# A change to a kernel

A Trainium2 kernel in raw Bass. Each change is traced through the code before it is run; then its result is given, and at the end why.

## The inputs

From the reference program:

~~~python
kernel_name = 'mk_decoder_preln_d1_seqx_r4_6ab490'
~~~

The reference program's inputs, by name, type and shape:

~~~text
x: float32 [8, 256, 512]
ctx_2048: float32 [8, 256, 512]
L0_attn_w_qkv: float32 [1536, 512]
L0_attn_w_out: float32 [512, 512]
L0_xattn_encoding: float32 [2, 1, 1, 512, 16]
L0_xattn_Wq: float32 [256, 256]
L0_xattn_bq: float32 [256]
L0_xattn_Wk: float32 [256, 256]
L0_xattn_bk: float32 [256]
L0_xattn_Wv: float32 [256, 256]
L0_xattn_bv: float32 [256]
L0_xattn_Wm: float32 [256, 256]
L0_xattn_bm: float32 [256]
L0_ffn_Wg: float32 [16, 512]
L0_ffn_W1: float32 [16, 352, 512]
L0_ffn_W3: float32 [16, 352, 512]
L0_ffn_W2: float32 [16, 512, 352]
L0_ffn_Ws1: float32 [704, 512]
L0_ffn_Ws3: float32 [704, 512]
L0_ffn_Ws2: float32 [512, 704]
~~~

## The kernel

This version passes the check below. Parts that the changes do not touch are left out, as marked.

~~~python
import numpy as np
import concourse.bass as bass
from concourse import mybir
from contextlib import ExitStack
P = 128
B, S, D = 8, 256, 512
T = B * S
NT = T // P
H = 16
G = 512
DC = D // P
HD = D // H
CH = S
CC = CH // P
XHD = CH // H
E, GR, EG = 16, 4, 4
# ... lines 17 to 19 left out
I = 352
IC = (I + P - 1) // P
IP = IC * P
I_ROWS = [min(P, I - c * P) for c in range(IC)]
EW = 2 * DC * I
WC = EW + IC * D
# ... lines 26 to 28 left out
TILES = 2 * ((MAX_TILES + 1) // 2) + 4
# ... lines 30 to 35 left out
MASKED = -1e30
M_CLAMP = 60000.0
PRODUCTS = ((0, 0), (0, 1), (1, 0))
QB, PB, PR = 96, 96, 97
# ... lines 40 to 46 left out
class Chain:
    def __init__(self, engine, sem, per_round=0, turn=0):
        self.engine, self.sem, self.n = engine, sem, 0
        self.base = per_round * turn
    def __call__(self, instruction):
        instruction.then_inc(self.sem, 1)
        self.n += 1
        return self.base + self.n
    def then_wait(self, instruction):
        self.engine.wait_ge(self.sem, self(instruction))
def split_product(nc, out, lhs, rhs, chunks):
    last = None
    for c in range(chunks):
        for n, (a, b) in enumerate(PRODUCTS):
# ... lines 61 to 72 stand in the diff
        pairs = sb("pair", [P, 4, 2, D], F16) if rows is None else None
        pair = (lambda t: pairs[:, t % 4, :, :]) if rows is None else (lambda t: rows[:, t, :, :])
        turned = ctx.enter_context(nc.psum_tensor(f"{name}_turned", [P, 4, 2, DC, P], F16))
        loaded = [sem(f"loaded{q}") for q in range(4)]
        dve_chain, moments_ready, std_ready = sem("dve_chain"), sem("moments_ready"), sem("std_ready")
        norm_ready, high_ready, low_ready = sem("norm_ready"), sem("high_ready"), sem("low_ready")
        turn_ready, stored = sem("turn_ready"), sem("stored")
        block = ctx.enter_context(nc.Block())
        quarter = lambda a, q: a[:, 4 * q:4 * q + 4]
        @block.sync
        def _(sp):
            if source is not None:
                for q in range(4):
                    sp.dma_start(x_sb[:, 4 * q:4 * q + 4, :],
                                 source[4 * q:4 * q + 4].rearrange("t p d -> p t d")).then_inc(loaded[q], 16)
        before(block)
        @block.vector
        def _(dve):
            link = Chain(dve, dve_chain)
# ... lines 92 to 103 stand in the diff
                dve.wait_ge(std_ready, q + 1)
                link.then_wait(nc.vector.reciprocal(quarter(rstd, q), quarter(std, q)))
            def normalise(t):
                if t >= 4:
                    dve.wait_ge(low_ready, t - 3)
                nc.vector.tensor_scalar(norm[:, t % 4, :], x_sb[:, t, :], moments[:, t, 0:1], rstd[:, t:t + 1],
                                        ALU.subtract, ALU.mult).then_inc(norm_ready, 1)
            def low_part(t):
                dve.wait_ge(high_ready, t + 1)
                nc.vector.tensor_tensor(pair(t)[:, 1, :], norm[:, t % 4, :], pair(t)[:, 0, :],
                                        ALU.subtract).then_inc(low_ready, 1)
            measure(0)
# ... lines 116 to 130 left out
        def _(act):
            def root(q):
                act.wait_ge(moments_ready, q + 1)
                nc.scalar.activation(quarter(std, q), quarter(std, q), ACT.Sqrt).then_inc(std_ready, 1)
            def keep(t):
                act.wait_ge(turn_ready, t + 1)
                nc.scalar.activation(
                    xn[:, :, :, t * P:(t + 1) * P].rearrange("p h c n -> p (h c) n"),
                    turned[:, t % 4, :, :, :].rearrange("p h c n -> p (h c) n"), ACT.Copy).then_inc(stored, 1)
            root(0)
            for t in range(NT):
                act.wait_ge(norm_ready, t + 1)
                if t >= 4 and rows is None:
                    act.wait_ge(turn_ready, t - 3)
                nc.scalar.activation(pair(t)[:, 0, :], norm[:, t % 4, :], ACT.Copy).then_inc(high_ready, 1)
                if t + 2 < NT and (t + 2) % 4 == 0:
                    root((t + 2) // 4)
                if t >= 2:
                    keep(t - 2)
            keep(NT - 2)
            keep(NT - 1)
        @block.tensor
        def _(pe):
            for t in range(NT):
                pe.wait_ge(low_ready, t + 1)
                if t >= 4:
                    pe.wait_ge(stored, t - 3)
                for h in range(2):
                    for c in range(DC):
# ... lines 160 to 166 stand in the diff
        self.loaded = [ctx.enter_context(nc.semaphore(f"split_loaded{n}")) for n in range(DC + 1)]
# ... lines 168 to 195 stand in the diff
    SCALE = float(HD) ** -0.5
    with ExitStack() as ctx:
        sb = lambda n, s, d: ctx.enter_context(nc.sbuf_tensor(f"sa_{n}", s, d))
        pb = lambda n, s, d: ctx.enter_context(nc.psum_tensor(f"sa_{n}", s, d))
        sem = lambda n: ctx.enter_context(nc.semaphore(f"sa_{n}"))
        w = sb("w", [P, 2, DC, 3 * D], F16)
        wo = sb("wo", [P, 2, DC, D], F16)
        xn = sb("xn", [P, 2, DC, T], F16)
        zeros = sb("zeros", [P, 2 * D], F16)
        identb = sb("identb", [P, P], BF16)
        mask4 = sb("mask4", [P, 4, P], BF16)
        mask2 = sb("mask2", [P, 2, 2, P], BF16)
        maskt = sb("maskt", [P, 3, P], BF16)
        with ExitStack() as raws:
            raw = raws.enter_context(nc.sbuf_tensor("sa_raw", [P, DC, 3 * D], F32))
            rawo = raws.enter_context(nc.sbuf_tensor("sa_rawo", [P, DC, D], F32))
            jobs = [(wqkv_dram.rearrange("(c p) e -> p c e", p=P)[:, c], raw[:, c, :],
# ... lines 213 to 219 stand in the diff
        v = sb("v", [P, 4, D], F32)
        ones = sb("ones", [P, HD], F32)
        mx = sb("mx", [P, 4, H], F32)
# ... lines 223 to 228 left out
        yt = sb("yt", [P, 2, DC, G], F16)
        scratch = nc.dram_tensor("sa_scratch", (2, 2 * D, G), F16).ap()
        proj = pb("proj", [P, 2, G], F32)
# ... lines 232 to 238 stand in the diff
        st_done, exp_done, pv_done, norm_done = sem("st_done"), sem("exp_done"), sem("pv_done"), sem("norm_done")
        y_high, y_low, dve_chain = sem("y_high"), sem("y_low"), sem("dve_chain")
        UNITS, SCORES, PAIRS = 16, 24, 16
# ... lines 242 to 268 stand in the diff
            with pe.Fori(0, T // G) as g:
                def unit(u, lhs, rhs):
                    pe.wait_ge(proj_free, UNITS * g + u + 1)
                    split_product(nc, proj[:, u % 2, :], lhs, rhs, DC).then_inc(proj_done, 1)
                for u in range(2 * DC):
                    unit(u, lambda a, c: w[:, a, c, u * P:(u + 1) * P], lambda b, c: xn[:, b, c, bass.ds(g * G, G)])
                for t in range(4):
                    unit(2 * DC + t, lambda a, c: xn[:, a, c, bass.ds(g * G + t * P, P)],
# ... lines 277 to 279 left out
                for bb in range(2):
                    for hq in range(4):
                        for part in range(3):
# ... lines 283 to 287 left out
                            mask = mask2[:, :, :, :].rearrange("p a b c -> p (a b c)") if part \
                                else mask4[:, :, :].rearrange("p a c -> p (a c)")
                            nc.tensor.matmul(bank, identb[:, :], mask, start=True, stop=False, skip_group_check=True)
                            for k in range(heads):
                                h = 4 * hq + (2 * (part - 1) if part else 0) + k
                                last = nc.tensor.matmul(bank[:, k * keys:(k + 1) * keys],
                                                        qs[0:QB, h, q0:q0 + P],
                                                        ks[0:QB, h, bb * S:bb * S + keys],
# ... lines 296 to 301 stand in the diff
                for t in range(4):
                    last = nc.tensor.transpose(mtp[:, t * P:(t + 1) * P], nm[:, t, :], ident[:, :])
                last.then_inc(mt_done, 1)
                def transposed_scores(p):
# ... lines 306 to 308 left out
                    for i in range(2):
                        h, bank = 4 * hq + 2 * jj + i, sc[:, 2 * (p % 2) + i, :]
                        k0 = bb * S
                        nc.tensor.matmul(bank[:, 0:3 * P], identb[:, :], maskt[:, :, :].rearrange("p a c -> p (a c)"),
                                         start=True, stop=False, skip_group_check=True)
                        nc.tensor.matmul(bank[:, 0:S], ks[0:PR, h, k0:k0 + P], qs[0:PR, h, k0:k0 + S],
# ... lines 315 to 350 left out
        def _(dve):
            dve.sem_inc(proj_free, 2)
            dve.sem_inc(norm_done, 1)
            with dve.Fori(0, T // G) as g:
                link = Chain(dve, dve_chain, DVE_LINKS, g)
# ... lines 356 to 376 left out
                link.then_wait(nc.vector.tensor_scalar(nmf[:, :, :], mx[:, :, :], -1.0, M_CLAMP, ALU.mult, ALU.min))
                nc.vector.tensor_scalar(nm[:, :, :], nmf[:, :, :], -M_CLAMP, None, ALU.max).then_inc(neg_ready, 1)
                for hq in range(4):
# ... lines 380 to 383 left out
                    link.then_wait(nc.vector.reciprocal(rden[:, :], sums))
# ... lines 385 to 393 left out
        def _(act):
            with act.Fori(0, T // G) as g:
                for u in range(2 * DC):
                    act.wait_ge(proj_done, UNITS * g + u + 1)
                    nc.scalar.activation(qk[:, 0, u, :], proj[:, u % 2, :], ACT.Copy).then_inc(high_ready, 1)
                act.wait_ge(mt_done, g + 1)
                nc.scalar.activation(mt[:, :], pv[0:H, 0:G // 2].bitcast(F16), ACT.Copy).then_inc(mt_ready, 1)
                def high(hq):
                    act.wait_ge(norm_done, 4 * g + hq + 2)
                    nc.scalar.activation(yt[:, 0, hq, :], yf[:, hq % 2, :], ACT.Copy).then_inc(y_high, 1)
                for p in range(PAIRS):
                    act.wait_ge(st_done, PAIRS * g + p + 1)
                    if p >= 4:
                        act.wait_ge(pv_done, 8 * g + p // 2 - 1)
                    nc.scalar.activation(pt[:, p % 4, :, 0:3 * P], sc[:, 2 * (p % 2):2 * (p % 2) + 2, 0:3 * P],
                                         ACT.Exp, scale=SCALE).then_inc(exp_done, 1)
                    if p % 4 == 3 and p > 3:
                        high(p // 4 - 1)
# ... lines 412 to 417 stand in the diff
                    nc.gpsimd.tensor_tensor(yt[:, 1, hq, :], yf[:, hq % 2, :], yt[:, 0, hq, :],
                                            ALU.subtract).then_inc(y_low, 1)
            pool.wait_ge(cleared, 16 * (CLEARS + 1) * T // G)
        @block.sync
        def _(sp):
            with sp.Fori(0, T // G) as g:
                for side in range(2):
# ... lines 425 to 429 left out
                    tile, parts = (ks, (0, 1, 0)) if side else (qs, (0, 0, 1))
                    for r, part in enumerate(parts):
# ... lines 432 to 443 left out
                sp.dma_start(qs[PB:PR, :, :], mt[:, :]).then_inc(row_loaded, 16)
def row_moments(nc, name, x_sb, mean, rstd, beside):
    with ExitStack() as ctx:
        sb = lambda n, s, d: ctx.enter_context(nc.sbuf_tensor(f"{name}_{n}", s, d))
        sem = lambda n: ctx.enter_context(nc.semaphore(f"{name}_{n}"))
        stats = sb("stats", [P, NT, 6], F32)
        moments = sb("moments", [P, NT, 2], F32)
        std = sb("std", [P, NT], F32)
        dve_chain, moments_ready, std_ready = sem("dve_chain"), sem("moments_ready"), sem("std_ready")
        block = ctx.enter_context(nc.Block())
        beside(block)
        @block.vector
        def _(dve):
            link = Chain(dve, dve_chain)
            for t in range(NT):
                link(nc.vector.bn_stats(stats[:, t, :], x_sb[:, t, :]))
            dve.wait_ge(dve_chain, NT)
            for t in range(NT):
                link(nc.vector.bn_aggr(moments[:, t, :], stats[:, t, :]))
            dve.wait_ge(dve_chain, 2 * NT)
            nc.vector.tensor_scalar(std[:, :], moments[:, :, 1], EPS, None, ALU.add).then_inc(moments_ready, 1)
            link(nc.vector.tensor_copy(mean[:, :], moments[:, :, 0]))
            dve.wait_ge(std_ready, 1)
            nc.vector.reciprocal(rstd[:, :], std[:, :])
        @block.scalar
# ... lines 469 to 475 stand in the diff
    FIRST_PIECE = 4
    WP = 2 * NP
# ... lines 478 to 480 left out
    before = {}
    for t in range(-2, B + 1):
        for what, ahead, k in USERS:
            if 0 <= t + ahead < B:
                before[what, t + ahead, k] = len(before)
    with ExitStack() as ctx:
        sb = lambda n, s, d: ctx.enter_context(nc.sbuf_tensor(f"ca_{n}", s, d))
        pb = lambda n, s, d: ctx.enter_context(nc.psum_tensor(f"ca_{n}", s, d))
        sem = lambda n: ctx.enter_context(nc.semaphore(f"ca_{n}"))
        w = sb("w", [P, 2, 3, CC, CH], F16)
        wm = sb("wm", [P, 2, 4, CH], F16)
        mean = sb("mean", [P, NT], F32)
        rstd = sb("rstd", [P, NT], F32)
        with ExitStack() as raws:
            raw = raws.enter_context(nc.sbuf_tensor("ca_raw", [P, 3, CC, CH], F32))
# ... lines 496 to 502 stand in the diff
        cx = sb("cx", [P, 2, 2, CC, G], F16)
        wraw = sb("wraw", [P, 3, IC * D // 2], F32)
# ... lines 505 to 509 left out
        bm = sb("bm", [P, CC], F32)
        bv = sb("bv", [P, H, XHD], F32)
# ... lines 512 to 516 left out
        ks = sb("ks", [P, SLOTS, PAIRS, G], F16)
# ... lines 518 to 523 left out
        pt = sb("pt", [P, 8, G], F32)
        turned = sb("turned", [P, G // 32, 32], F32)
        rden = sb("rden", [P, G // 32], F32)
# ... lines 527 to 532 stand in the diff
        st = pb("st", [P, RING, G], F32)
        pv = pb("pv", [P, G], F32)
        loads, made, signed = sem("loads"), sem("made"), sem("signed")
        filled, emptied = sem("filled"), sem("emptied")
        swapped, rolled, rotated = sem("swapped"), sem("rolled"), sem("rotated")
        high_ready, low_ready = sem("high_ready"), sem("low_ready")
# ... lines 539 to 545 left out
        y_high, y_low, dve_chain = sem("y_high"), sem("y_low"), sem("dve_chain")
# ... lines 547 to 549 left out
        with nc.Block() as block:
            @block.sync
            def _(sp):
                for f in range(2):
                    for j in range(8):
                        sp.dma_start(freq[j * XHD:(j + 1) * XHD, f, :], enc_dram[f]).then_inc(loads, 16)
                sp.dma_start(bqk[:, :], b_dram).then_inc(loads, 16)
                sp.dma_start(bm[:, :], bm_dram).then_inc(loads, 16)
                sp.dma_start(bv[:, :, :].rearrange("p h d -> p (h d)"), bv_dram).then_inc(loads, 16)
                sp.wait_ge(loads, 16 * 19)
            @block.gpsimd
            def _(pool):
                nc.gpsimd.memset(identh[:, :], 0.0).then_inc(made, 1)
                nc.gpsimd.memset(va[:, :, :, :, :], 1.0).then_inc(signed, 1)
                nc.gpsimd.memset(quot[:, :, :], 0.0).then_inc(signed, 1)
                pool.wait_ge(made, 1)
                nc.gpsimd.affine_select(out=identh[:, :], in_=identh[:, :], compare_op=ALU.not_equal, fill=1.0,
                                        base=0, pattern=[[-1, P]], channel_multiplier=1).then_inc(signed, 1)
                nc.gpsimd.iota(signi[:, :], pattern=[[0, 1]], base=0, channel_multiplier=1).then_inc(made, 1)
            @block.vector
            def _(dve):
                one_pair = float(np.array([1, 1], np.float16).view(np.float32)[0])
                nc.vector.memset(ks[:, :, :, :].rearrange("p s h n -> p (s h n)").bitcast(F32), one_pair
                                 ).then_inc(signed, 1)
                dve.wait_ge(made, 2)
                nc.vector.tensor_scalar(signi[:, :], signi[:, :], 1, None, ALU.bitwise_and).then_inc(made, 1)
                dve.wait_ge(made, 3)
                nc.vector.tensor_scalar(sign[:, :], signi[:, :], 2.0, -1.0, ALU.mult, ALU.add).then_inc(made, 1)
                dve.wait_ge(made, 4)
                dve.wait_ge(loads, 16 * 19)
                nc.vector.tensor_scalar(freq[:, 1, :], freq[:, 1, :], sign[:, 0:1], None, ALU.mult).then_inc(made, 1)
        block = ctx.enter_context(nc.Block())
# ... lines 582 to 585 left out
        def _(pe):
# ... lines 587 to 616 left out
            def score(c, qd, k):
                m, pair, qt = 4 * (QUADS * c + qd) + k, 2 * (qd // 4) + k // 2, qd % 4
# ... lines 619 to 622 left out
                rows = slice(64 * (k % 2), 64 * (k % 2) + ROWS)
                nc.tensor.matmul(sc[:, m % RING, :], qs[rows, c % SLOTS, pair, qt * P:(qt + 1) * P],
                                 ks[rows, c % SLOTS, pair, :], start=True, stop=True).then_inc(score_done[k % 2], 1)
            def transposed_score(b, qd, k):
                m, pair, kt = 4 * (QUADS * b + qd) + k, 2 * (qd // 4) + k // 2, qd % 4
# ... lines 628 to 632 left out
                rows = slice(64 * a, 64 * a + ROWS + 1)
# ... lines 634 to 648 left out
            def turn(t, attend, maxima, projects, pairs, ends):
# ... lines 650 to 672 left out
        def _(dve):
            link = Chain(dve, dve_chain)
            def normalise(j, c):
                nc.vector.tensor_scalar(norm[:, j, :], x_sb[:, 2 * c + j, :], mean[:, 2 * c + j:2 * c + j + 1],
                                        rstd[:, 2 * c + j:2 * c + j + 1], ALU.subtract, ALU.mult).then_inc(norm_ready, 1)
            for j in range(CC):
                normalise(j, 0)
            def swap(u, e):
                dve.wait_ge(emptied, before["project", e, u] + 1)
# ... lines 682 to 696 left out
            def clamp(g, c, negated):
                dve.wait_ge(dve_chain, negated)
# ... lines 699 to 705 left out
            def divide(hq, b, inverted):
                dve.wait_ge(dve_chain, inverted)
                return link(nc.vector.tensor_tensor(
                    quot[:, :, 0:XHD], turned[:, :, 0:XHD],
                    rden[:, :].rearrange("p (a o) -> p a o", o=1).to_broadcast([P, G // 32, XHD]), ALU.mult))
            def turn_back(hq, b, divided):
                dve.wait_ge(dve_chain, divided)
# ... lines 713 to 715 left out
            def keep_values(kt, c):
                dve.wait_ge(filled, before["values", c, kt] + 1)
                nc.vector.tensor_tensor(va[:, c % 2, kt, :, 0:XHD], proj[:, 0:CH].rearrange("p (h d) -> p h d", h=H),
                                        bv[:, :, :], ALU.add).then_inc(emptied, 1)
            def residual(oc, b):
# ... lines 721 to 729 stand in the diff
                    hq, of, to = (g, b, c) if qd else (3, b - 1, b)
                    if maxima:
                        maximum(c, qd, 0)
# ... lines 733 to 765 left out
        def _(act):
            def split_piece(m):
# ... lines 768 to 771 left out
                nc.scalar.activation(wpair[:, m % 2, 0, 0:n], wraw[:, m % 3, 0:n], ACT.Copy).then_inc(w_high, 1)
# ... lines 773 to 808 left out
            def turn(t, attend, maxima, projects, pairs, ends):
# ... lines 810 to 838 left out
        def _(pool):
# ... lines 840 to 865 left out
            def turn(t, attend, maxima, projects, pairs, ends):
# ... lines 867 to 885 left out
        def _(sp):
# ... lines 887 to 913 left out
            def load_rows(g, c):
                sp.wait_ge(emptied, before["maxima", c, g] + 1)
# ... lines 916 to 921 left out
            def turn(t, attend, maxima, projects, pairs, ends):
# ... lines 923 to 940 left out
            turns(turn)
            for k in range(2):
                sp.wait_ge(w_stored[k], 16 * (WP // 2))
class SharedExpert:
# ... lines 945 to 947 left out
    def __init__(self, nc, ctx, name, expert, xn, we_dram, sems, turn, beside):
        self.nc, self.xn, self.turn = nc, xn, turn
        self.units, self.tiles = turn * self.HIDDEN, turn * NT
# ... lines 951 to 957 stand in the diff
        self.down = pair[:, :, EW:WC].rearrange("p h (c d) -> p h c d", c=IC)
        self.gate = sb("gate", [P, 2, G], F32)
# ... lines 960 to 964 left out
        (self.ab_done, self.lin_done, self.h_high, self.y_done, self.added, self.pool_product,
         self.dve_product, self.low_ready) = sems
        self.by_pool = 0 if turn else self.BY_POOL
    @staticmethod
    def semaphores(nc, ctx):
        return [ctx.enter_context(nc.semaphore(f"sh_{n}"))
# ... lines 971 to 979 left out
    def tensor(self, pe, between=lambda g: None):
# ... lines 981 to 983 left out
        def hidden(g):
            for c in range(IC):
                rows = I_ROWS[c]
# ... lines 987 to 1006 left out
    def scalar(self, act):
        nc = self.nc
        for n in range(self.HIDDEN):
            g, c, rows, k = n // IC, n % IC, I_ROWS[n % IC], n % 2
# ... lines 1011 to 1014 left out
            nc.scalar.activation(self.lin[0:rows, k, :], self.ab[0:rows, k, 1, :], ACT.Copy).then_inc(self.lin_done, 1)
# ... lines 1016 to 1020 left out
    def product(self, engine, compute, n):
        rows, k = I_ROWS[n % IC], n % 2
# ... lines 1023 to 1025 left out
        compute.tensor_tensor(self.hf[0:rows, k, :], self.gate[0:rows, k, :], self.lin[0:rows, k, :],
                              ALU.mult).then_inc(self.pool_product if n < self.by_pool else self.dve_product, 1)
    def low_part(self, engine, compute, n):
        g, c, rows, k = n // IC, n % IC, I_ROWS[n % IC], n % 2
        engine.wait_ge(self.h_high, self.units + n + 1)
        compute.tensor_tensor(self.ht[0:rows, g % 2, 1, c, :], self.hf[0:rows, k, :],
                              self.ht[0:rows, g % 2, 0, c, :], ALU.subtract).then_inc(self.low_ready, 1)
    def add(self, dve, x_sb, tile):
# ... lines 1034 to 1040 stand in the diff
        sem = lambda n: ctx.enter_context(nc.semaphore(f"ro_{n}"))
        raw = sb("raw", [P, DC, E], F32)
# ... lines 1043 to 1049 stand in the diff
        lg = sb("lg", [P, NT, E], F32)
        s = sb("s", [P, NT, E], F32)
        col = sb("col", [P, NT], F32)
# ... lines 1053 to 1056 left out
        before = sb("before", [P, E, E], BF16)
        earlier = sb("earlier", [P, P], BF16)
# ... lines 1059 to 1066 left out
        base = sb("base", [P, E], F32)
        ones = sb("ones", [P, E], F32)
# ... lines 1069 to 1075 left out
        made, logits_ready, shifted, exped, chain = (
            sem("made"), sem("logits_ready"), sem("shifted"), sem("exped"), sem("chain"))
        masks_ready, placed, routed, sent = sem("masks_ready"), sem("placed"), sem("routed"), sem("sent")
        block = ctx.enter_context(nc.Block())
        @block.sync
        def _(sp):
            for dram, pair, loaded in first_pairs:
                sp.dma_start(pair, dram).then_inc(loaded, 16)
        @block.gpsimd
        def _(pool):
            nc.gpsimd.memset(before[:, :, :], 1.0).then_inc(made, 1)
            nc.gpsimd.memset(earlier[:, :], 1.0).then_inc(made, 1)
            nc.gpsimd.memset(every[:, :], 1.0).then_inc(made, 1)
            nc.gpsimd.iota(tile_no[:, :], pattern=[[1, TILES]], base=0, channel_multiplier=0,
                           allow_small_or_imprecise_dtypes=True).then_inc(made, 1)
            pool.wait_ge(made, 4)
            nc.gpsimd.affine_select(out=before[:, :, :], in_=before[:, :, :], compare_op=ALU.is_gt, fill=0.0,
                                    base=0, pattern=[[1, E], [-1, E]], channel_multiplier=0).then_inc(made, 1)
            nc.gpsimd.affine_select(out=earlier[:, :], in_=earlier[:, :], compare_op=ALU.is_gt, fill=0.0,
                                    base=0, pattern=[[1, P]], channel_multiplier=-1).then_inc(made, 1)
# ... lines 1096 to 1106 left out
        def _(pe):
            for t in range(NT):
                last = split_product(nc, logits[:, t, :], lambda a, c: xn[:, a, c, t * P:(t + 1) * P],
                                     lambda b, c: wg[:, b, c, :], DC)
            last.then_inc(logits_ready, 1)
            def between(g):
                pe.wait_ge(masks_ready, 1)
                flat = chosen16[:, :, :].rearrange("p t e -> p (t e)")
                at = bass.ds(((g + 1) >> 1) & 1, 1)
                nc.tensor.matmul(spots[:, at, 0, :, :].rearrange("p o t e -> p (o t e)"), earlier[:, :], flat,
                                 start=True, stop=True)
                nc.tensor.matmul(spots[:, at, 1, :, :].rearrange("p o t e -> p (o t e)"), every[:, :], flat,
                                 start=True, stop=True).then_inc(placed, 1)
            shared.tensor(pe, between)
        @block.vector
        def _(dve):
            link = Chain(dve, chain)
# ... lines 1124 to 1208 left out
        def _(act):
            act.wait_ge(shifted, 1)
            nc.scalar.activation(s[:, :, :], lg[:, :, :], ACT.Exp).then_inc(exped, 1)
            shared.scalar(act)
def routed_experts(nc, ident, route, we_dram, w, pairs_loaded, slot_rows, slot_outs, jobs):
    SHARES, LOADS = 16, 4
    with ExitStack() as ctx:
        sb = lambda n, s, d: ctx.enter_context(nc.sbuf_tensor(f"re_{n}", s, d))
        pb = lambda n, s, d: ctx.enter_context(nc.psum_tensor(f"re_{n}", s, d))
        sem = lambda n: ctx.enter_context(nc.semaphore(f"re_{n}"))
# ... lines 1219 to 1239 left out
        block = ctx.enter_context(nc.Block())
# ... lines 1241 to 1243 left out
        def _(sp):
            tiles = slot_rows.rearrange("(t p) n -> t p n", p=P)
            def turn_rows(s, tile):
                sp.dma_start_transpose(xt[:, s, :, :], tiles[bass.ds(tile, 1)].rearrange("o p n -> (o p) n")
                                       ).then_inc(x_loaded[s], 16)
            for s in range(2):
                turn_rows(s, s)
            n = turns(sp)
            with sp.Fori(0, n) as i:
                for s in range(2):
                    sp.wait_ge(ab_done, 2 * i + s + 1)
                    sp.sem_inc(slot_free, 1)
                    turn_rows(s, 2 * i + 2 + s)
        @block.gpsimd
        def _(pool):
# ... lines 1259 to 1270 left out
            for e in range(2, E):
                done = pool.value_load(route["ends"][0:1, e - 2:e - 1], min_val=0, max_val=TILES)
# ... lines 1273 to 1298 left out
        def _(pe):
# ... lines 1300 to 1335 left out
            with pe.Fori(0, n) as i:
                owners = pe.value_load(route["owners"][0:1, bass.ds(2 * i, 1)], min_val=0, max_val=OWNER ** 3 - 1)
                at = [slot_of(owners, d) for d in range(3)]
                arrived = [arrival_of(owners, d) for d in (1, 2)]
# ... lines 1340 to 1346 left out
        def _(act):
            def gated(s, tile):
                act.wait_ge(a_done, tile + 1)
                nc.scalar.activation(gate[:, s, :], ab[:, s, 0, 0:I], ACT.Silu).then_inc(gate_ready, 1)
                act.wait_ge(h_ready, tile + 2)
                nc.scalar.activation(hp[:, s, 0, :], hf[:, s, :], ACT.Copy).then_inc(h_high, 1)
            n = turns(act)
            gated(0, 0)
            with act.Fori(0, n) as i:
                for s in range(2):
                    tile = 2 * i + s
                    gated(1 - s, tile + 1)
                    act.wait_ge(ys_ready, tile + 3)
                    act.dma_start(slot_outs.rearrange("(t p) n -> t p n", p=P)[tile], ys[:, s, :]
                                  ).then_inc(y_stored[s], 16)
# ... lines 1362 to 1391 left out
def combine_and_share(nc, sems, x_sb, xn, route, we_dram, slot_outs, out_dram, routed):
    RING = 8
    with ExitStack() as ctx:
        sb = lambda n, s, d: ctx.enter_context(nc.sbuf_tensor(f"co_{n}", s, d))
        sem = lambda n: ctx.enter_context(nc.semaphore(f"co_{n}"))
# ... lines 1397 to 1401 left out
        block = ctx.enter_context(nc.Block())
        @block.gpsimd
        def _(pool):
            for m, (t, k) in enumerate(fetches):
                if m >= RING:
                    pool.wait_ge(used, m - RING + 1)
                nc.gpsimd.indirect_dma_start(
                    out=yg[:, m % RING, :], out_offset=None, in_=slot_outs,
                    in_offset=bass.IndirectOffsetOnAxis(ap=route["index"][:, t, k:k + 1], axis=0)
                ).then_inc(fetched[m % RING], 16)
        @block.tensor
        def _(pe):
            shared.tensor(pe)
        @block.scalar
        def _(act):
            shared.scalar(act)
        @block.vector
        def _(dve):
            def combine(count):
                for m in order[:count]:
                    t, k = fetches[m]
                    dve.wait_ge(fetched[m % RING], 16 * (m // RING + 1))
                    nc.vector.scalar_tensor_tensor(x_sb[:, t, :], yg[:, m % RING, :], route["weight"][:, t, k:k + 1],
                                                   x_sb[:, t, :], ALU.mult, ALU.add).then_inc(used, 1)
                    dve.wait_ge(used, m + 1)
                del order[:count]
            order = list(range(len(fetches)))
            for g in range(shared.ROUNDS + 1):
                for n in range(g * IC, min(g * IC + IC, shared.HIDDEN)):
                    shared.product(dve, nc.vector, n)
                    combine(2)
                    shared.low_part(dve, nc.vector, n)
                    combine(2)
                if g >= 1:
                    for t in range(4 * g - 4, 4 * g):
                        dve.wait_ge(used, len(fetches) - len(order))
                        shared.add(dve, x_sb, t)
                        dve.wait_ge(shared.added, shared.tiles + t + 3)
                        combine(1)
            combine(len(order))
        @block.sync
        def _(sp):
            for t in range(0, NT, 4):
                sp.wait_ge(used, TOPK * (t + 4))
                sp.wait_ge(shared.added, shared.tiles + t + 6)
                sp.dma_start(out_dram[t:t + 4].rearrange("t p d -> p t d"), x_sb[:, t:t + 4, :]).then_inc(stored, 16)
            sp.wait_ge(stored, 16 * (NT // 4))
def decoder_block(nc, a):
# ... lines 1450 to 1455 stand in the diff
        cleared = ctx.enter_context(nc.semaphore("cleared"))
        we_pairs = nc.dram_tensor("we_pairs", (2, P, 2, WC), F16).ap()
        slot_rows = nc.dram_tensor("slot_rows", (TILES * P, 2 * D), F16).ap()
        slot_outs = nc.dram_tensor("slot_outs", (TILES * P, D), F32).ap()
        with nc.Block() as block:
            @block.gpsimd
            def _(pool):
                nc.gpsimd.memset(ident[:, :], 0.0).then_inc(made, 1)
                pool.wait_ge(made, 1)
# ... lines 1465 to 1471 stand in the diff
            sems = SharedExpert.semaphores(nc, ffn)
            route = {
# ... lines 1474 to 1477 left out
                "pairs": sf("fx_pairs", [1, 1], I32),
            }
# ... lines 1480 to 1486 stand in the diff
def laid_out(inputs):
    get = lambda k: np.asarray(inputs[k])
    heads = lambda m: m.reshape(XHD, H, *m.shape[1:]).swapaxes(0, 1).reshape(CH, *m.shape[1:])
    pad = lambda m, axis: np.concatenate(
        [m, np.zeros([IP - I if n == axis else s for n, s in enumerate(m.shape)], m.dtype)], axis)
    wx = np.stack([heads(get(f"L0_xattn_W{s}")).T for s in "qkv"])
    bx = np.concatenate([heads(get(f"L0_xattn_b{s}")).reshape(CC, P) for s in "qk"]).T
    wm = np.zeros((4, P, CH), np.float32)
    order = [2 * g + j // 2 + H // 2 * (1 - j % 2) for g in range(4) for j in range(4)]
    wm.reshape(4, 4, 2, XHD, CH)[:, :, 0] = heads(get("L0_xattn_Wm").T).reshape(H, XHD, CH)[order].reshape(4, 4, XHD, CH)
    both = lambda routed, shared: np.concatenate([routed, shared.reshape(SH, I, D)])
    up = np.stack([both(get(f"L0_ffn_W{n}"), get(f"L0_ffn_Ws{n}")) for n in (1, 3)], 1)
    up = up.reshape(EA, 2, I, DC, P).transpose(0, 4, 3, 1, 2).reshape(EA, P, EW)
# ... lines 1500 to 1528 left out
~~~

## The check

Each version is built for the chip and then run in the instruction-level simulator with its race detector on. The run must end, and the outputs must be finite and agree with the reference within bounds. A version can fail by a data race, a semaphore race, a deadlock, NaN or inf, wrong values, a read of memory that it has not written, or a refusal by the build. The simulator fills memory that was never written with NaN and refuses most reads of bytes that still belong to an earlier tile.

## Change 1, to the kernel above

~~~diff
--- before.py
+++ after.py
@@ -61,12 +61,12 @@
             last = nc.tensor.matmul(out, lhs(a, c), rhs(b, c), start=(c == 0 and n == 0),
                                     stop=(c == chunks - 1 and n == len(PRODUCTS) - 1))
     return last
-def layer_norm(nc, name, x_sb, xn, ident, rows=None, source=None, before=lambda block: None, after=lambda block: None):
+def layer_norm(nc, name, x_sb, xn, ident, rows=None, source=None, before=lambda block: None, moments=None, measured=0):
     with ExitStack() as ctx:
         sb = lambda n, s, d: ctx.enter_context(nc.sbuf_tensor(f"{name}_{n}", s, d))
         sem = lambda n: ctx.enter_context(nc.semaphore(f"{name}_{n}"))
         stats = sb("stats", [P, NT, 6], F32)
-        moments = sb("moments", [P, NT, 2], F32)
+        moments = sb("moments", [P, NT, 2], F32) if moments is None else moments
         std = sb("std", [P, NT], F32)
         rstd = sb("rstd", [P, NT], F32)
         norm = sb("norm", [P, 4, D], F32)
@@ -92,12 +92,15 @@
             def measure(q):
                 if source is not None:
                     dve.wait_ge(loaded[q], 16)
-                for t in range(4 * q, 4 * q + 4):
-                    measured = link(nc.vector.bn_stats(stats[:, t, :], x_sb[:, t, :]))
-                dve.wait_ge(dve_chain, measured)
-                for t in range(4 * q, 4 * q + 4):
-                    gathered = link(nc.vector.bn_aggr(moments[:, t, :], stats[:, t, :]))
-                dve.wait_ge(dve_chain, gathered)
+                left = range(max(measured, 4 * q), 4 * q + 4)
+                for t in left:
+                    link(nc.vector.bn_stats(stats[:, t, :], x_sb[:, t, :]))
+                if left:
+                    dve.wait_ge(dve_chain, link.n)
+                for t in left:
+                    link(nc.vector.bn_aggr(moments[:, t, :], stats[:, t, :]))
+                if left:
+                    dve.wait_ge(dve_chain, link.n)
                 nc.vector.tensor_scalar(quarter(std, q), moments[:, 4 * q:4 * q + 4, 1], EPS, None, ALU.add
                                         ).then_inc(moments_ready, 1)
             def invert(q):
@@ -160,7 +163,6 @@
                         last = nc.tensor.transpose(turned[:, t % 4, h, c, :],
                                                    pair(t)[:, h, c * P:(c + 1) * P], ident[:, :])
                 last.then_inc(turn_ready, 1)
-        after(block)
 class WeightSplit:
     def __init__(self, nc, ctx):
         self.nc = nc
@@ -168,28 +170,29 @@
         self.high_ready = ctx.enter_context(nc.semaphore("split_high_ready"))
         self.low_ready = ctx.enter_context(nc.semaphore("split_low_ready"))
         self.loads, self.done = [0] * (DC + 1), 0
-    def __call__(self, jobs, block=None):
-        if block is None:
-            with self.nc.Block() as block:
-                return self(jobs, block)
+    def __call__(self, jobs, block, casts_by):
         for n in range(len(jobs)):
             self.loads[n] += 16
-        self.programs(block, jobs, list(self.loads), self.done)
+        self.programs(block, jobs, list(self.loads), self.done, casts_by)
         self.done += len(jobs)
-    def programs(self, block, jobs, arrived, done):
+    def programs(self, block, jobs, arrived, done, casts_by):
         nc, loaded, high_ready, low_ready = self.nc, self.loaded, self.high_ready, self.low_ready
         @block.sync
         def _(sp):
             for n, (dram, raw, _pair) in enumerate(jobs):
                 sp.dma_start(raw, dram).then_inc(loaded[n], 16)
-        @block.scalar
-        def _(act):
-            for n, (_dram, raw, pair) in enumerate(jobs):
-                act.wait_ge(loaded[n], arrived[n])
-                nc.scalar.activation(pair[0], raw, ACT.Copy).then_inc(high_ready, 1)
+        if casts_by == "scalar":
+            @block.scalar
+            def _(act):
+                for n, (_dram, raw, pair) in enumerate(jobs):
+                    act.wait_ge(loaded[n], arrived[n])
+                    nc.scalar.activation(pair[0], raw, ACT.Copy).then_inc(high_ready, 1)
         @block.gpsimd
         def _(pool):
             for n, (_dram, raw, pair) in enumerate(jobs):
+                if casts_by == "gpsimd":
+                    pool.wait_ge(loaded[n], arrived[n])
+                    nc.gpsimd.tensor_copy(pair[0], raw).then_inc(high_ready, 1)
                 pool.wait_ge(high_ready, done + n + 1)
                 nc.gpsimd.tensor_tensor(pair[1], raw, pair[0], ALU.subtract).then_inc(low_ready, 1)
 def self_attention(nc, split, x_sb, ident, x_dram, wqkv_dram, wout_dram, slot_rows, slot_outs, cleared):
@@ -213,7 +216,30 @@
                      (w[:, 0, c, :], w[:, 1, c, :])) for c in range(DC)]
             jobs.append((wout_dram.rearrange("(c p) e -> p c e", p=P), rawo[:, :, :],
                          (wo[:, 0], wo[:, 1])))
-            layer_norm(nc, "sa_ln", x_sb, xn, ident, source=x_dram, before=lambda block: split(jobs, block))
+            made, made_f = sem("made"), sem("made_f")
+            def constants(block):
+                @block.gpsimd
+                def _(pool):
+                    nc.gpsimd.memset(mask4[:, :, :], 0.0).then_inc(made, 1)
+                    nc.gpsimd.memset(mask2[:, :, :, :], 0.0).then_inc(made, 1)
+                    nc.gpsimd.memset(maskt[:, :, :], 0.0).then_inc(made, 1)
+                    nc.gpsimd.memset(identb[:, :], 0.0).then_inc(made, 1)
+                    nc.gpsimd.memset(zeros[:, :], 0.0).then_inc(made_f, 1)
+                    pool.wait_ge(made, 4)
+                    nc.gpsimd.affine_select(out=mask4[:, :, :], in_=mask4[:, :, :], compare_op=ALU.is_ge, fill=MASKED,
+                                            base=0, pattern=[[0, 4], [-1, P]], channel_multiplier=1).then_inc(made_f, 1)
+                    nc.gpsimd.affine_select(out=mask2[:, :, 1, :], in_=mask2[:, :, 1, :], compare_op=ALU.is_ge,
+                                            fill=MASKED, base=0, pattern=[[0, 2], [-1, P]], channel_multiplier=1
+                                            ).then_inc(made_f, 1)
+                    nc.gpsimd.affine_select(out=maskt[:, 0:3:2, :], in_=maskt[:, 0:3:2, :], compare_op=ALU.is_ge,
+                                            fill=MASKED, base=0, pattern=[[0, 2], [1, P]], channel_multiplier=-1
+                                            ).then_inc(made_f, 1)
+                    nc.gpsimd.affine_select(out=identb[:, :], in_=identb[:, :], compare_op=ALU.not_equal, fill=1.0,
+                                            base=0, pattern=[[-1, P]], channel_multiplier=1).then_inc(made_f, 1)
+            def beside(block):
+                constants(block)
+                split(jobs, block, "gpsimd")
+            layer_norm(nc, "sa_ln", x_sb, xn, ident, source=x_dram, before=beside)
         qk = sb("qk", [P, 2, 2 * DC, G], F16)
         qs = sb("qs", [P, H, G], F16)
         ks = sb("ks", [P, H, G], F16)
@@ -232,7 +258,7 @@
         sc = pb("sc", [P, 4, G], F32)
         pv = pb("pv", [P, G], F32)
         den = pb("den", [P, G], F32)
-        made, made_f = sem("made"), sem("made_f")
+        ones_made = sem("ones_made")
         proj_done, proj_free, high_ready = sem("proj_done"), sem("proj_free"), sem("high_ready")
         spilled, stacked, maxed, score_done = sem("spilled"), sem("stacked"), sem("maxed"), sem("score_done")
         neg_ready, mt_done, mt_ready, row_loaded = sem("neg_ready"), sem("mt_done"), sem("mt_ready"), sem("row_loaded")
@@ -242,27 +268,6 @@
         def weighed(hq):
             return (proj[:, 0, :], proj[:, 1, :]) if hq % 2 else (pv[:, :], den[:, :])
         DVE_LINKS = 5
-        with nc.Block() as block:
-            @block.gpsimd
-            def _(pool):
-                nc.gpsimd.memset(mask4[:, :, :], 0.0).then_inc(made, 1)
-                nc.gpsimd.memset(mask2[:, :, :, :], 0.0).then_inc(made, 1)
-                nc.gpsimd.memset(maskt[:, :, :], 0.0).then_inc(made, 1)
-                nc.gpsimd.memset(identb[:, :], 0.0).then_inc(made, 1)
-                nc.gpsimd.memset(ones[:, :], 1.0).then_inc(made_f, 1)
-                nc.gpsimd.memset(zeros[:, :], 0.0).then_inc(made_f, 1)
-                pool.wait_ge(made, 4)
-                nc.gpsimd.affine_select(out=mask4[:, :, :], in_=mask4[:, :, :], compare_op=ALU.is_ge, fill=MASKED,
-                                        base=0, pattern=[[0, 4], [-1, P]], channel_multiplier=1).then_inc(made_f, 1)
-                nc.gpsimd.affine_select(out=mask2[:, :, 1, :], in_=mask2[:, :, 1, :], compare_op=ALU.is_ge, fill=MASKED,
-                                        base=0, pattern=[[0, 2], [-1, P]], channel_multiplier=1).then_inc(made_f, 1)
-                nc.gpsimd.affine_select(out=maskt[:, 0:3:2, :], in_=maskt[:, 0:3:2, :], compare_op=ALU.is_ge, fill=MASKED,
-                                        base=0, pattern=[[0, 2], [1, P]], channel_multiplier=-1).then_inc(made_f, 1)
-                nc.gpsimd.affine_select(out=identb[:, :], in_=identb[:, :], compare_op=ALU.not_equal, fill=1.0,
-                                        base=0, pattern=[[-1, P]], channel_multiplier=1).then_inc(made_f, 1)
-            @block.vector
-            def _(dve):
-                nc.vector.memset(ks[PB:PR, :, :], 1.0).then_inc(made_f, 1)
         block = ctx.enter_context(nc.Block())
         @block.tensor
         def _(pe):
@@ -296,6 +301,7 @@
                                                         start=False, stop=(k == heads - 1), skip_group_check=True)
                             last.then_inc(score_done, 1)
                             n += 1
+                pe.wait_ge(ones_made, 2)
                 pe.wait_ge(neg_ready, g + 1)
                 pe.wait_ge(norm_done, 4 * g + 1)
                 mtp = pv[0:H, 0:G // 2].bitcast(F16)
@@ -412,6 +418,9 @@
                 high(3)
         @block.gpsimd
         def _(pool):
+            nc.gpsimd.memset(ones[:, :], 1.0).then_inc(ones_made, 1)
+            pool.wait_ge(ones_made, 1)
+            nc.gpsimd.memset(ks[PB:PR, :, :], 1.0).then_inc(ones_made, 1)
             with pool.Fori(0, T // G) as g:
                 for hq in range(4):
                     pool.wait_ge(y_high, 4 * g + hq + 1)
@@ -469,7 +478,7 @@
         def _(act):
             act.wait_ge(moments_ready, 1)
             nc.scalar.activation(std[:, :], std[:, :], ACT.Sqrt).then_inc(std_ready, 1)
-def cross_attention(nc, split, x_sb, ctx_dram, enc_dram, w_dram, b_dram, bv_dram, wm_dram, bm_dram, we_dram, we_pairs):
+def cross_attention(nc, split, x_sb, ctx_dram, enc_dram, w_dram, b_dram, bv_dram, wm_dram, bm_dram, we_dram, we_pairs, moments):
     SCALE = float(XHD) ** -0.5
     PAIRS, QUADS, GROUPS, SLOTS = H // 2, 16, 4, 3
     RING, ROWS = 3, 3 * XHD
@@ -496,7 +505,7 @@
             rawm = raws.enter_context(nc.sbuf_tensor("ca_rawm", [P, 4, CH], F32))
             jobs = [(w_dram.rearrange("s (c p) e -> p s c e", p=P), raw[:, :, :, :], (w[:, 0], w[:, 1])),
                     (wm_dram.rearrange("q p e -> p q e"), rawm[:, :, :], (wm[:, 0], wm[:, 1]))]
-            row_moments(nc, "ca_ln", x_sb, mean, rstd, beside=lambda block: split(jobs, block))
+            row_moments(nc, "ca_ln", x_sb, mean, rstd, beside=lambda block: split(jobs, block, "scalar"))
         norm = sb("norm", [P, CC, G], F32)
         xn = sb("xn", [P, 2, CC, G], F16)
         rawc = sb("rawc", [P, CC, G], F32)
@@ -527,6 +536,7 @@
         quot = sb("quot", [P, G // 32, 32], F32)
         yf = sb("yf", [P, 2, G], F32)
         yt = sb("yt", [P, 2, GROUPS, G], F16)
+        stats = sb("stats", [P, 2, 6], F32)
         scratch = nc.dram_tensor("ca_scratch", (2, 4, P, G), F16).ap()
         proj = pb("proj", [P, G], F32)
         sc = pb("sc", [P, RING, G], F32)
@@ -721,9 +731,15 @@
                 dve.wait_ge(filled, before["out", b, oc] + 1)
                 nc.vector.scalar_tensor_tensor(x_sb[:, 2 * b + oc, :], proj[:, :], bm[:, oc:oc + 1],
                                                x_sb[:, 2 * b + oc, :], ALU.add, ALU.add).then_inc(emptied, 1)
+            def measure(t):
+                link.then_wait(nc.vector.bn_stats(stats[:, t % 2, :], x_sb[:, t, :]))
+                link.then_wait(nc.vector.bn_aggr(moments[:, t, :], stats[:, t % 2, :]))
             def turn(t, attend, maxima, projects, pairs, ends):
                 b, c, e, f = t, t + 1, t + 2, t + 3
                 for qd in range(QUADS):
+                    if t == B - 1 and 6 <= qd < 6 + NT // 2 - 1:
+                        measure(2 * (qd - 6))
+                        measure(2 * (qd - 6) + 1)
                     g = qd // 4 - 1
                     weighed = qd % 4 == 0 and (attend if qd else ends)
                     grouped = qd % 4 == 0 and (maxima if qd else attend)
@@ -951,7 +967,8 @@
         sb = lambda n, s, d: ctx.enter_context(nc.sbuf_tensor(f"{name}_{n}", s, d))
         pb = lambda n, s, d: ctx.enter_context(nc.psum_tensor(f"{name}_{n}", s, d))
         pair = sb("pair", [P, 2, WC], F16)
-        halves = [(0, EW), (EW, WC)]
+        cuts = (0, EW // 2, EW, (EW + WC) // 2, WC) if turn == 0 else (0, EW, WC)
+        halves = list(zip(cuts[:-1], cuts[1:]))
         with nc.sbuf_tensor(f"{name}_raw", [P, WC], F32) as raw:
             beside([(we_dram[expert, :, a:b], raw[:, a:b], (pair[:, 0, a:b], pair[:, 1, a:b])) for a, b in halves])
         self.up = pair[:, :, 0:EW].rearrange("p h (c j i) -> p h c j i", c=DC, j=2)
@@ -1034,7 +1051,7 @@
         dve.wait_ge(self.y_done, self.tiles + tile + 1)
         self.nc.vector.tensor_tensor(x_sb[:, tile, :], self.yp[:, tile % 2, :], x_sb[:, tile, :],
                                      ALU.add).then_inc(self.added, 1)
-def route_and_share(nc, split, sems, ident, x_sb, xn, rows, route, wg_dram, we_dram, slot_rows, first_pairs):
+def route_and_share(nc, split, sems, ident, x_sb, moments, xn, rows, route, wg_dram, we_dram, slot_rows, first_pairs):
     with ExitStack() as ctx:
         sb = lambda n, s, d: ctx.enter_context(nc.sbuf_tensor(f"ro_{n}", s, d))
         pb = lambda n, s, d: ctx.enter_context(nc.psum_tensor(f"ro_{n}", s, d))
@@ -1043,7 +1060,8 @@
         wg = sb("wg", [P, 2, DC, E], F16)
         router = (wg_dram.rearrange("(c p) e -> p c e", p=P), raw[:, :, :], (wg[:, 0], wg[:, 1]))
         normalise = lambda jobs: layer_norm(nc, "fx_ln", x_sb, xn, ident, rows=rows,
-                                            before=lambda block: split([router] + jobs, block))
+                                            before=lambda block: split([router] + jobs, block, "gpsimd"),
+                                            moments=moments, measured=NT - CC)
         shared = SharedExpert(nc, ctx, "sh0", E, xn, we_dram, sems, 0, normalise)
         spots = pb("spots", [P, 2, 2, NT, E], F32)
         places, logits = spots[:, 0, :, :, :], spots[:, 1, 0, :, :]
@@ -1450,6 +1468,7 @@
     with ExitStack() as ctx:
         sb = lambda n, s, d: ctx.enter_context(nc.sbuf_tensor(n, s, d))
         x_sb = sb("x_sb", [P, NT, D], F32)
+        moments = sb("moments", [P, NT, 2], F32)
         ident = sb("ident", [P, P], F16)
         made = ctx.enter_context(nc.semaphore("ident_made"))
         split = WeightSplit(nc, ctx)
@@ -1465,7 +1484,7 @@
                 nc.gpsimd.affine_select(out=ident[:, :], in_=ident[:, :], compare_op=ALU.not_equal, fill=1.0,
                                         base=0, pattern=[[-1, P]], channel_multiplier=1).then_inc(made, 1)
         self_attention(nc, split, x_sb, ident, a["x"], a["wqkv"], a["wout"], slot_rows, slot_outs, cleared)
-        cross_attention(nc, split, x_sb, a["ctx"], a["enc"], a["wx"], a["bx"], a["bv"], a["wm"], a["bm"], a["we"], we_pairs)
+        cross_attention(nc, split, x_sb, a["ctx"], a["enc"], a["wx"], a["bx"], a["bv"], a["wm"], a["bm"], a["we"], we_pairs, moments)
         with ExitStack() as ffn:
             sf = lambda n, s, d: ffn.enter_context(nc.sbuf_tensor(n, s, d))
             xn = sf("fx_xn", [P, 2, DC, T], F16)
@@ -1480,7 +1499,7 @@
             w = sf("fx_w", [P, 2, 2, WC], F16)
             pairs_loaded = [ffn.enter_context(nc.semaphore(f"pairs_loaded{k}")) for k in range(2)]
             with nc.sbuf_tensor("fx_rows", [P, NT, 2, D], F16) as rows:
-                route_and_share(nc, split, sems, ident, x_sb, xn, rows, route, a["wg"], a["we"], slot_rows,
+                route_and_share(nc, split, sems, ident, x_sb, moments, xn, rows, route, a["wg"], a["we"], slot_rows,
                                 [(we_pairs[e], w[:, e, :, :], pairs_loaded[e]) for e in range(2)])
             combine_and_share(nc, sems, x_sb, xn, route, a["we"], slot_outs, a["out"],
                               lambda jobs: routed_experts(nc, ident, route, a["we"], w, pairs_loaded, slot_rows, slot_outs, jobs))
~~~

### Trace

1. Hunks in order.
   - `layer_norm`: loses `after`, gains `moments` and `measured`. `measure(q)` loops over `left`.
   - `WeightSplit`: requires `block` and `casts_by`. The cast goes to scalar or gpsimd (`loaded`, `high_ready`).
   - `self_attention`: constants move into the layer-norm block. `ones` and `ks[PB:PR]` are set by gpsimd in the main block. New semaphore `ones_made`; PE waits for 2.
   - `cross_attention`: takes `moments`, adds `stats` [P,2,6], `measure(t)`, and calls at t == B-1.
   - `SharedExpert`: four pieces when `turn == 0`.
   - `route_and_share`: passes `moments` and `measured=NT - CC`, casts by gpsimd.
   - `decoder_block`: allocates `moments`.

2. `measure` in `layer_norm` with `measured=0`. For q=0, left = 0..3: four links take `dve_chain` to 4, then the wait is on `link.n` = 4. Four `bn_aggr` links give 8, wait 8. The old code waited on the returned `base + n` with base 0, which is the same number. The old local `measured` assignment is gone, so the name reads the parameter and there is no unbound local. For q=3, left = 12..15. Equal to the old behaviour.

3. `measure` with `measured = NT - CC`. CC = 256/128 = 2, so 14. q=0: range(14, 4) is empty and falsy, so no link and no wait; `tensor_scalar` reads `moments[:, 0:4, 1]`. q=1 and q=2: range(14, 8) and range(14, 12), also empty. q=3: range(14, 16) handles 14 and 15, with waits for both stages. Tiles 0 to 13 therefore have to come from cross attention. `invert` still waits `std_ready` and chains its reciprocal, independent of the missing links.

4. Who writes tiles 0 to 13? The condition `t == B - 1 and 6 <= qd < 6 + NT // 2 - 1` gives t=7, qd 6 to 12. qd=6 does tiles 0,1; qd=9 does 6,7; qd=12 does 12,13. Seven trips, 14 tiles, exactly the set skipped later. The calls stand outside any test of `attend` or `maxima`, and `range(QUADS)` is 16, so all run.

5. Are those x rows final? `residual(oc, b)` updates `x_sb[:, 2 * b + oc, :]`. Tiles 0..11 belong to batches 0..5, tiles 12,13 to batch 6, tiles 14,15 to batch 7. The line `hq, of, to = (g, b, c) if qd else (3, b - 1, b)` shows that the last group of batch b-1 is weighed at qd=0 of turn b. Batch 6 thus closes its attention at the start of turn 7, and its `out` projections follow in that turn or later. The calls of `residual` are in left-out lines, as is `USERS`. Tiles 12,13 are measured last, at qd=12, three quarters of the turn after that weighing. The printed lines do not contradict this; they do not fix the exact qd of `residual(1, 6)` either. Batch 7 is left to turn 8, matching the two tiles left for `fx_ln`.

6. Is the residual write complete before `bn_stats` reads it? The Trainium skill's Vector engine page says the DRAIN does not make a same-engine read-after-write safe. `residual` increments `emptied`; `proj` is one bank, and each later user on DVE begins with `dve.wait_ge(filled, before[...] + 1)`. The PE line that would wait for `emptied` before refilling is left out, but a single `proj` needs it. An intervening chained and waited DVE instruction, such as the `measure` calls from qd=6 on, also puts a completed instruction on the strict FIFO after an early residual. Tiles 12,13 have ten or more waited instructions before them if the residual is early.

7. `stats` reuse. `measure(t)` waits after `bn_stats` and again after `bn_aggr`. Slot t % 2 is rewritten only after both waits of t-2. `moments[:, t, :]` is two fp32 values, the `bn_aggr` shape already used. No hazard inside.

8. Effect on `dve_chain` in cross attention. `link` has base 0, and `clamp`, `divide`, `turn_back` wait on values handed through Python (`negated`, `inverted`, `divided`). Inserting 28 links shifts every later value along with its consumer. A fixed-number wait by another engine would break, but no such line is printed. All increments come from one in-order engine.

9. Cross-function visibility. `moments` is allocated in `decoder_block`'s context before everything, so nothing reuses it. The cross-attention block closes before `fx_ln` starts. x rows 0..13 have no printed writer between the two. For this `moments`, epsilon is added only in `layer_norm`, so values match.

10. Cast on gpsimd. For n: `pool.wait_ge(loaded[n], arrived[n])`, `tensor_copy(pair[0], raw)` inc `high_ready`, wait `done + n + 1`, then subtract. First call: done 0, jobs 5, values 1..5. Cross attention: scalar raises to 6,7, pool waits 6 then 7. Third call: done 7, five jobs, 8..12. Both operands are SBUF, so the no-PSUM rule holds, and SWDGE is not involved. The wait between copy and subtract also covers consecutive Pool instructions. The low half is computed from the actual rounded high half.

11. Semaphore array length. `loaded` has DC + 1 = 5. Router plus four pieces = 5 jobs, indices 0..4. `loads`: all 16; then 32,32,16,16,16; then 48,48,32,32,32. Each `arrived` equals the cumulative DMA increments, and each previous arrival was awaited. No overrun, no shared in-flight count.

12. Pieces. EW = 2·4·352 = 2816, WC = 2816 + 1536 = 4352. Cuts 0, 1408, 2816, 3584, 4352: contiguous, no gap. With `turn` 1 the cuts stay 0, EW, WC, so the job list for `routed_experts` is unchanged in count.

13. Constants in the layer-norm block. `mask4`, `mask2`, `maskt`, `identb`, `zeros` are allocated before `raws`, so they survive. Four memsets give `made` 4, waited before the selects. `made_f` now reaches 5 rather than 7; no wait on it is printed. `ones` and `ks`, allocated after `raws` closes, are rightly not touched there. Two gpsimd programs on one block resemble the two sync programs (`layer_norm` and `split`) already placed on one block.

14. `ones` and `ks` row 96. Pool: memset `ones` →1, wait 1, memset `ks[PB:PR]` →2. PE waits `ones_made` ≥ 2 before the `mtp` transposes, hence before the first `ks[0:PR...]` read in `transposed_scores`. The earlier scores read only `ks[0:QB...]`, rows 0..95. `ones` is named for the weight sums, which need `exp_done` and come after; those lines are left out. The sync engine's stacking fills three parts, and row 96 of `ks` has no other printed writer. In trips g=1..3 the semaphore stays at 2 and the wait passes. Pool does not wait on PE before its memsets, so no cycle.

15. Removed block. It also separated layer norm from the main block, but `layer_norm` closes its own block, so the `raw` reads end before `ks` (possibly over `raw`) is written.

16. Callers. Every printed `split(...)` now passes block and engine, and no printed call uses `after`. Space: 128 bytes move outward and 48 are added, a small growth.

17. Weighing. No fault is established. The riskiest new access is `bn_stats` on `x_sb` tiles 12,13 at qd=12 of turn 7. It rests on the batch-6 residual coming earlier in that turn, which the qd=0 weighing of batch b-1 supports but no printed line pins. A late residual would give wrong or racing moments. Second is the PE read of `ks` row 96, closed by `pe.wait_ge(ones_made, 2)`. A pass is the forecast.

Verdict before the run: it passes the check (chance of passing: 84 in 100).

### Result

The version passed the check. It also gave the right result on a Trainium2 chip.

## Why change 1 passed

A near version failed with a data race:

~~~text
RaceCondition: Serialization hazard (Pool instruction with Q7 core 6 writing SBUF partitions 96-111 then Pool instruction with Q7 core 0 writing SBUF partitions 96-111): the earlier instruction is Pool instruction #28 and engine Pool is only synchronized with Pool instructions through #27 when the current instruction issues; two Q7 cores both reading, or both writing, the same 16 SBUF partitions at the same time can corrupt data and hang the Pool engine (seen on trn2 hardware). Make the Pool engine wait for the earlier instruction's completion before it issues the current one.
Earlier instruction:
[cut]
~~~

From that version to this one:

~~~diff
--- before.py
+++ after.py
@@ -420,4 +420,5 @@
         def _(pool):
             nc.gpsimd.memset(ones[:, :], 1.0).then_inc(ones_made, 1)
+            pool.wait_ge(ones_made, 1)
             nc.gpsimd.memset(ks[PB:PR, :, :], 1.0).then_inc(ones_made, 1)
             with pool.Fori(0, T // G) as g:
~~~

The change moves `memset(ks[PB:PR, :, :], 1.0)` from VectorE to Pool, right behind `memset(ones[:, :], 1.0)`. `ones` starts at partition 0 and spans all 128, so core 6 writes partitions 96-111. `ks[PB:PR]` is partition 96 alone, and cores are counted from the operand's start, so core 0 writes in 96-111. Two cores would then be on one group of 16 partitions, although the two tensors' bytes differ.

`pool.wait_ge(ones_made, 1)` between the memsets waits for the first one's completion. The near version lacks exactly that line. Its message names core 6 and then core 0, both writing partitions 96-111, and says Pool was synchronized only through #27 when the instruction after #28 issued. The operands are not named in the cut text, but the one differing line and the partitions fit these two memsets. The rule comes from the message, which reports the hazard as seen on trn2. The Trainium skill's GPSIMD Engine Reference adds that consecutive Pool instructions are not a barrier between cores.

Before the change the `ks` memset ran on VectorE, so no such Pool pair existed. Readers are covered too: PE waits `ones_made` at 2 before the transposed scores. The passing version also gave the right result on a chip.

The trace in hindsight. Step 14 listed "memset `ones` →1, wait 1, memset `ks[PB:PR]` →2", the deciding sequence, but used it only to order PE's reads. It did not ask why Pool must wait between two memsets of different tensors, and step 17 ranked the `x_sb` tiles first. Steps 5, 6 and 8 rested on left-out lines: the calls of `residual`, PE's wait on `emptied`, and other waits on `dve_chain`. The pass settles that the batch 6 residual is ordered before `bn_stats` in the simulated program.

To carry over. When a memset or other compute moves to Pool, compare its start partition with that of the Pool instruction before it. If different starts put two cores on the same 16 partitions, both reading or both writing, look for a completion wait or an explicit drain between them, even when the tensors are different.
